# A change to a kernel

A Trainium2 kernel in raw Bass for eight cores. Each change is traced through the code before it is run; then its result is given, and at the end why.

## The inputs

From the reference program:

~~~python
kernel_name = 'mk_recurrent_d1_jaxref_2048_3717c6'
~~~

The reference program's inputs, by name, type and shape, before any split over the cores:

~~~text
L0_attn_x: float32 [4, 4096, 2048]
L0_attn_nu_log: float32 [256]
L0_attn_theta_log: float32 [256]
L0_attn_B_re: float32 [256, 2048]
L0_attn_B_im: float32 [256, 2048]
L0_attn_C_re: float32 [2048, 256]
L0_attn_C_im: float32 [2048, 256]
L0_attn_D: float32 [2048]
L0_ffn_w_router: float32 [2048]
L0_ffn_b_router: float32 []
L0_ffn_norm1_w: float32 [2048]
L0_ffn_wv: float32 [2048, 2048]
L0_ffn_bv: float32 [2048]
L0_ffn_wo: float32 [2048, 2048]
L0_ffn_norm2_w: float32 [2048]
L0_ffn_w_gate: float32 [2048, 5632]
L0_ffn_w_up: float32 [2048, 5632]
L0_ffn_w_down: float32 [5632, 2048]
~~~

## The kernel

This version passes the check below. Parts that the changes do not touch are left out, as marked.

~~~python
import numpy as np
import contextlib
import concourse.bass as bass
import concourse.mybir as mybir
from concourse.bass_utils import run_bass_kernel_spmd
F32 = mybir.dt.float32
BF16 = mybir.dt.bfloat16
U8 = mybir.dt.uint8
AL = mybir.AluOpType
AF = mybir.ActivationFunctionType
D = 2048
NK = 16
T = 2048
TS = 1024
NSUB = 2
FFC = 44
NG = 2
NR = 5
NWT = 32 + 2 * FFC + 3 * NK
L = 512
NCH = T // L
INV_D = float(np.float32(1.0 / D))
TWOPI = float(np.float32(2 * np.pi))
PI = float(np.pi)
C_NU, C_TH, C_MAG, C_COS, C_SIN = 0, 2, 4, 6, 8
C_S1, C_S2 = 10, 12
C_SW = 14
C_GR, C_GIM = 16, 18
C_BS = 20
C_T1, C_GAM = 24, 26
C_WR, C_WI = 28, 30
STARTS = [4, 7, 10, 12, 14, 16, 19, 21]
def stream_tile(w):
    if w < 64:
        return w % 32
    return 32 + (w - 64) % (NWT - 32)
def w_p3(s, e):
    return 32 * s + e
def w_p4(s, d):
    return 32 * s + NK + d
def w_p5(s, j):
    return 64 + (NWT - 32) * s + 2 * j
def w_p6(s, d):
    return 64 + (NWT - 32) * s + 2 * FFC + 3 * d
def unit_bank(u):
    return [0, 1, 2, 3, 6, 4, 5][u % 7] if u < 32 else (u - 32) % 6
def unit_ahead(u):
    return max(w for w in range(u) if unit_bank(w) == unit_bank(u))
DVE_CAST = [2, 5, 8, 11, 14]
NCA = NK - len(DVE_CAST)
def act_casts(k):
    return k + 1 - dve_casts(k)
def dve_casts(k):
    return len([t for t in DVE_CAST if t <= k])
def gu_pair(s, n):
    return n % 3 if s == 0 else (n + 2) % 4
def dn_bank(d):
    return 4 if d % 2 == 0 else 0
def xh_no(s, d):
    if s == 0:
        return d if d < 8 else None
    return None if 4 <= d < 10 else 8 + d if d < 4 else 2 + d
def hsq_no(s, d):
    return NK + NK * s + d
def st_tiles(e):
    return [e] if e < 4 else [2 * e - 4, 2 * e - 3] if e < 10 else []
def nb_tiles(j):
    return range(0) if j < 1 or j > 10 else range(4 * j - 4, 4 * j) if j < 3 else range(3 * j - 1, 3 * j + 2)
R_START = 24
def u_units(c):
    return 2 * c
def build_nc():
    nc = bass.Bass("TRN2", target_bir_lowering=False)
    xT = nc.dram_tensor("xT", [D, T], F32, kind="ExternalInput")
    xNB = nc.dram_tensor("xNB", [D, T], F32, kind="ExternalInput")
    xTok = nc.dram_tensor("xTok", [TS, D], F32, kind="ExternalInput")
    xNBTok = nc.dram_tensor("xNBTok", [T, D], F32, kind="ExternalInput")
    wst = nc.dram_tensor("wst", [NWT, 128, 2048], F32, kind="ExternalInput")
    Bcat = nc.dram_tensor("Bcat", [128, NK * 512], F32, kind="ExternalInput")
    vparams = nc.dram_tensor("vparams", [128, 64], F32, kind="ExternalInput")
    router_w = nc.dram_tensor("router_w", [128, 16], F32, kind="ExternalInput")
    lru_in = nc.dram_tensor("lru_in", [128, 4], F32, kind="ExternalInput")
    brouter = nc.dram_tensor("brouter", [128, 1], F32, kind="ExternalInput")
    cmask = nc.dram_tensor("cmask", [128, 1], F32, kind="ExternalInput")
    out_d = nc.dram_tensor("out", [D, T], F32, kind="ExternalOutput")
    hsp = nc.dram_tensor("hspill", [D, T], F32)
    rowsp = nc.dram_tensor("rowspill", [3, TS], F32)
    nbrow = nc.dram_tensor("nbrow", [2 * NCH, L], F32)
    m_bc = nc.alloc_sbuf_tensor("m_bc", [128, T], F32)
    r_bc = nc.alloc_sbuf_tensor("r_bc", [128, T], F32)
    rr1_bc = nc.alloc_sbuf_tensor("rr1_bc", [128, T], F32)
    mask_bc = nc.alloc_sbuf_tensor("mask_bc", [128, T], U8)
    Hbf = nc.alloc_sbuf_tensor("Hbf", [128, 4 * T], BF16)
    vp = nc.alloc_sbuf_tensor("vp", [128, 64], F32)
    small = nc.alloc_sbuf_tensor("small", [128, 32], F32)
    ones_f = nc.alloc_sbuf_tensor("ones_f", [128, 128], F32)
    ones_bf = nc.alloc_sbuf_tensor("ones_bf", [128, 128], BF16)
    negones_bf = nc.alloc_sbuf_tensor("negones_bf", [128, 1], BF16)
    cmask_sb = nc.alloc_sbuf_tensor("cmask_sb", [128, 1], F32)
    br_sb = nc.alloc_sbuf_tensor("br_sb", [128, 1], F32)
    sw_sb = nc.alloc_sbuf_tensor("sw_sb", [128, 16], F32)
    tm = nc.alloc_sbuf_tensor("tm", [128, 80], F32)
    sw_t = nc.alloc_sbuf_tensor("sw_t", [128, 16], F32)
    arena = nc.alloc_sbuf_tensor("arena", [128, 164 * 256], F32)
    arena_bf = arena.ap().bitcast(BF16)
    def arF(off_kb, cols):
        return arena[:, off_kb * 256:off_kb * 256 + cols]
    def arB(off_kb, cols):
        return arena_bf[:, off_kb * 512:off_kb * 512 + cols]
    ps = [nc.alloc_psum_tensor("ps%d" % i, [128, 512], F32) for i in range(8)]
# ... lines 111 to 140 left out
    nbst = arF(22, 12 * 32)
    nbtm = [tm[:, 8 * c:8 * c + 8] for c in range(NCH)]
    st1, mv1 = arF(104, 12 * NK), arF(108, 16)
    nbm, nbr = arF(136, L), arF(138, L)
    xc_buf = [0, 1, 0, 1, 0, 0, 0, 0]
    xc_use = [1, 1, 2, 2, 3, 4, 5, 6]
    es = contextlib.ExitStack()
    def sem(name):
        return es.enter_context(nc.semaphore(name))
    vp_in = sem("vp_in")
    small_in = sem("small_in")
    x0_in = [sem("x0_in%d" % i) for i in range(NK)]
    xl_in = [sem("xl_in%d" % i) for i in range(6)]
    rt_in = [sem("rt_in0"), sem("rt_in1")]
# ... lines 155 to 157 left out
    h6_in = [sem("h6_in0"), sem("h6_in1")]
    w_in = [sem("w_in%d" % i) for i in range(NR)]
    b_in = sem("b_in")
    xc_in = [[sem("xc_in%d%d" % (b, i)) for i in range(4)] for b in range(2)]
# ... lines 162 to 173 left out
    sm_mm = sem("sm_mm")
    m_rdy = sem("m_rdy")
    row_cp = sem("row_cp")
    tm_var = sem("tm_var")
    tm_root = sem("tm_root")
    w1_set = sem("w1_set")
    c_mm = sem("c_mm")
    c_rd = sem("c_rd")
    var_rdy = sem("var_rdy")
    rr_dve = sem("rr_dve")
# ... lines 184 to 197 left out
    hsq_rdy = sem("hsq_rdy")
    hsq_mm = sem("hsq_mm")
    rms_dve = sem("rms_dve")
    rms_rdy = sem("rms_rdy")
# ... lines 202 to 206 left out
    nb_acc = sem("nb_acc")
    nrow_out = sem("nrow_out")
    nb_in = sem("nb_in")
    nb_free = sem("nb_free")
    u_mm = sem("u_mm")
    u_ev = sem("u_ev")
    nb_var = sem("nb_var")
    nb_root = sem("nb_root")
    h_made = sem("h_made")
    g_mm = sem("g_mm")
# ... lines 217 to 224 left out
    def smc(c, w=1):
        return small[:, c:c + w]
    def o_tile(s, d):
        if xh_no(s, d) is None:
            return x0[d] if s == 0 else xl[(2 * NK + d - 4) % 6]
        return xh[xh_no(s, d) % 4]
    def spill_sem(s, d):
        if xh_no(s, d) is None:
            return (spilled_x0, 128) if s == 0 else (spilled_xl[d - 4], 16)
        return spilled[xh_no(s, d) % 4], 16 * (xh_no(s, d) // 4 + 1)
    def tensor(E):
        def weights(w):
            E.wait_ge(w_in[w % NR], 16 * (w // NR + 1))
            return ring[w % NR]
        def square_sum(n, bank, first, last):
            E.wait_ge(hsq_rdy, n + 1)
            for q in range(2):
                mm = E.matmul(ps[bank + q][:, :], ones_bf[:, :], hsq[n % 2][:, q * 512:(q + 1) * 512],
                              start=first, stop=last)
            mm.then_inc(hsq_mm, 1)
        def x_sum():
            E.wait_ge(acc_rdy, 1)
            for q in range(2):
                E.matmul(ps[6 + q][:, :], ones_f[:, :], accS[:, q * 512:(q + 1) * 512],
                         start=True, stop=True).then_inc(sm_mm, 1)
        def u_pair(c, pr):
            buf = xc[xc_buf[c]]
            E.wait_ge(u_ev, u_units(c) + pr)
            for i in range(2):
                for k in range(NK):
                    if i == 0 and k % 4 == 0:
                        E.wait_ge(xc_in[xc_buf[c]][k // 4], 16 * xc_use[c])
                    p = k * 512 + (pr + 2 * i) * 128
                    mm = E.matmul(ps[6 + i][:, :], bcat[:, p:p + 128], buf[:, k * L:(k + 1) * L],
                                  start=k == 0, stop=k == NK - 1)
            mm.then_inc(u_mm, 1)
        def b_sums():
            E.wait_ge(b_in, 16)
            for pl in range(4):
                for k in range(NK):
                    p = k * 512 + pl * 128
                    mm = E.matmul(ps[6][:, pl:pl + 1], bcat[:, p:p + 128], negones_bf[:, :],
                                  start=k == 0, stop=k == NK - 1)
            mm.then_inc(bs_mm, 1)
        def c_sum(e, wt):
            for k in range(NK):
                mm = E.matmul(ps[7][:, 2 * e:2 * e + 2], wt[:, k * 128:(k + 1) * 128], w1n[:, 2 * k:2 * k + 2],
                              start=k == 0, stop=k == NK - 1)
            mm.then_inc(c_mm, 1)
        E.wait_ge(ones_set, 1)
        E.wait_ge(w1_set, 1)
        first = [weights(w_p3(0, e)) for e in range(2)]
        for e in range(2):
            c_sum(e, first[e])
        for k in range(NK):
            if k in DVE_CAST:
                E.wait_ge(h1_dve, dve_casts(k))
            else:
                E.wait_ge(h1_rdy, act_casts(k))
            for u in range(4):
                mm = E.matmul(ps[unit_bank(u)][:, :], first[u // 2][:, k * 128:(k + 1) * 128],
                              h1_pl[k][:, u % 2 * 512:(u % 2 + 1) * 512], start=k == 0, stop=k == NK - 1)
                if k == NK - 1:
                    mm.then_inc(p_mm, 1)
            square_sum(k, 4, k == 0, k == NK - 1)
        E.wait_ge(c_rd, 2)
        x_sum()
        for s in range(NSUB):
            for e in range(2 if s == 0 else 0, NK):
                wt = weights(w_p3(s, e))
                if s == 0:
                    if e == 2:
                        E.wait_ge(m_rdy, 1)
                    E.wait_ge(c_rd, e)
                    c_sum(e, wt)
                for q in range(2):
                    u = 64 * s + 2 * e + q
                    if u in (5, 6):
                        E.wait_ge(var_rdy, u - 4)
                    elif u >= 7:
                        E.wait_ge(p_ev, unit_ahead(u) + 1)
                    for k in range(NK):
                        if s == 1 and e == 0 and q == 0:
                            E.wait_ge(h1_rdy, NCA + k + 1)
                        mm = E.matmul(ps[unit_bank(u)][:, :], wt[:, k * 128:(k + 1) * 128],
                                      h1_pl[k][:, q * 512:(q + 1) * 512], start=k == 0, stop=k == NK - 1)
                    mm.then_inc(p_mm, 1)
                if s == 1 and e < 2:
                    square_sum(hsq_no(0, NK - 2 + e), 6, False, e == 1)
            for d in range(NK):
                wt = weights(w_p4(s, d))
                for q in range(2):
                    u = 64 * s + 32 + 2 * d + q
                    E.wait_ge(p_ev, unit_ahead(u) + 1)
                    for e in range(NK):
                        if d == 0:
                            E.wait_ge(v_rdy, 32 * s + 2 * e + q + 1)
                        mm = E.matmul(ps[unit_bank(u)][:, :], wt[:, e * 128:(e + 1) * 128],
                                      v_pl[e][:, q * 512:(q + 1) * 512], start=e == 0, stop=e == NK - 1)
                    mm.then_inc(p_mm, 1)
                if d >= 2:
                    if d == 2 and s == 0:
                        E.wait_ge(p_ev, 32)
                    elif d == 2:
                        E.wait_ge(rms_dve, 1)
                    square_sum(hsq_no(s, d - 2), 6, d == 2, False)
        for s in range(NSUB):
            for j in range(FFC):
                wg = weights(w_p5(s, j))
                if j == 0:
                    E.wait_ge(h2_rdy, NK * (s + 1))
# ... lines 336 to 352 left out
                if s == 0 and j == 0:
                    square_sum(hsq_no(1, NK - 2), 6, False, False)
                    square_sum(hsq_no(1, NK - 1), 6, False, True)
                if s == 0 and j == 2:
                    E.wait_ge(rms_dve, 2)
                    b_sums()
                if s == 0 and j == STARTS[0]:
                    E.wait_ge(bs_ev, 1)
                if s == 0 and j - 1 in STARTS:
                    u_pair(STARTS.index(j - 1), 1)
                if s == 0 and j == R_START:
                    E.wait_ge(u_ev, u_units(2 * NCH))
                    E.wait_ge(w_sum, 1)
                    E.matmul(ps[6][:, 0:1], ones_f[:, :], sw_t[:, 0:1], start=True, stop=True).then_inc(s2_mm, 1)
                if s == 0 and j - R_START - NK in (0, 1):
# ... lines 368 to 373 left out
                    mm.then_inc(r_mm, 1)
                wu = weights(w_p5(s, j) + 1)
                for q in range(2):
                    bank = 2 * gu_pair(s, 2 * j + q) + 1
# ... lines 378 to 380 left out
                    mm.then_inc(up_mm, 1)
                if s == 0 and j in STARTS:
                    u_pair(STARTS.index(j), 0)
            for d in range(NK):
                b0 = dn_bank(d)
                for q in range(2):
# ... lines 387 to 392 left out
                    if s == 0 and d == 0:
                        E.wait_ge(u_ev, u_units(2 * NCH))
                    for t in range(3):
                        wd = weights(w_p6(s, d) + t)
# ... lines 397 to 411 left out
    def vector(E):
        def decay_part(step):
            E.wait_ge(act_set, [1, 2, 4, 5][step])
            if step == 0:
                E.tensor_single_scalar(smc(C_S2, 2), smc(C_S2, 2), 0.0, AL.max)
                E.drain()
                E.tensor_tensor(smc(C_MAG, 2), smc(C_S2, 2), smc(C_S1, 2), AL.add).then_inc(dve_set, 1)
            elif step == 1:
                E.tensor_tensor(smc(C_GAM, 2), smc(C_MAG, 2), smc(C_MAG, 2), AL.mult)
                E.drain()
                E.tensor_scalar(smc(C_GAM, 2), smc(C_GAM, 2), -1.0, 1.0, AL.mult, AL.add)
                E.drain()
                E.tensor_single_scalar(smc(C_GAM, 2), smc(C_GAM, 2), 0.0, AL.max).then_inc(dve_set, 1)
            elif step == 2:
                for i in range(8):
                    E.tensor_single_scalar(smc(C_S2, 2), smc(C_S1, 2), PI, AL.is_gt)
                    E.drain()
                    E.scalar_tensor_tensor(smc(C_S1, 2), smc(C_S2, 2), -TWOPI, smc(C_S1, 2), AL.mult, AL.add)
                    E.drain()
                E.sem_inc(dve_set, 1)
            else:
                E.tensor_tensor(smc(C_COS, 2), smc(C_S2, 2), smc(C_S2, 2), AL.mult)
                E.drain()
                E.tensor_scalar(smc(C_COS, 2), smc(C_COS, 2), -2.0, 1.0, AL.mult, AL.add)
                E.drain()
        def mean_of_first():
            for q in range(2):
                cc = q * 512
                E.wait_ge(sm_mm, q + 1)
                mm = E.tensor_single_scalar(m_bc[:, cc:cc + 512], ps[6 + q][:, :], INV_D, AL.mult)
            mm.then_inc(m_rdy, 1)
            E.drain()
        def norms_of_first():
            for q in range(2):
                cs = slice(q * 512, (q + 1) * 512)
                E.tensor_tensor(rowQ[:, cs], m_bc[:, cs], m_bc[:, cs], AL.mult)
                E.drain()
                if q == 0:
                    E.wait_ge(hsq_mm, NK)
                E.scalar_tensor_tensor(r_bc[:, cs], ps[4 + q][:, :], INV_D, rowQ[:, cs],
                                       AL.mult, AL.subtract).then_inc(var_rdy, 1)
                E.drain()
                E.tensor_scalar(rr1_bc[:, cs], r_bc[:, cs], 1.0 + 1e-6, 1e-11, AL.mult, AL.add)
                E.drain()
                E.reciprocal(rr1_bc[:, cs], rr1_bc[:, cs]).then_inc(rr_dve, 1)
        def scale_of_first():
            for q in range(2):
                cs = slice(q * 512, (q + 1) * 512)
                E.tensor_single_scalar(r_bc[:, cs], r_bc[:, cs], 1e-5, AL.add)
            E.drain()
            for q in range(2):
                cs = slice(q * 512, (q + 1) * 512)
                E.reciprocal(r_bc[:, cs], r_bc[:, cs]).then_inc(r_dve, 1)
        def c_read(e):
            E.wait_ge(c_mm, max(e + 1, 2))
            E.tensor_copy(cpair, ps[7][:, 2 * e:2 * e + 2]).then_inc(c_rd, 1)
            E.drain()
            E.tensor_tensor(negc[:, e:e + 1], cpair[:, 0:1], cpair[:, 1:2], AL.add)
            E.drain()
        var, t0, rv = tm[:, 24:32], tm[:, 32:40], tm[:, 48:56]
        rc, rc2 = tm[:, 56:64], tm[:, 64:72]
        def token_var():
            for i in range(8):
                E.bn_aggr(mv1[:, 2 * i:2 * i + 2], st1[:, 24 * i:24 * i + 24])
            E.drain()
            E.tensor_copy(tm[:, 72:80], mv1[:, 0:16:2])
            E.tensor_copy(var, mv1[:, 1:16:2])
            E.drain()
            E.tensor_single_scalar(t0, var, 1e-5, AL.add)
            E.drain()
            E.reciprocal(rc, t0)
            E.drain()
            E.tensor_tensor(rv, var, rc, AL.mult)
            E.drain()
            E.tensor_single_scalar(rv, rv, 1e-6, AL.add)
            E.drain()
            E.reciprocal(t0, rv)
            E.drain()
            E.tensor_tensor(rc2, t0, rc, AL.mult).then_inc(tm_var, 1)
        def router_acc(t):
            k, acc = t % NK, xh[2 + t // NK]
            E.wait_ge(rt_in[t % 2], 16 * (t // 2 + 1))
            if k == 0:
                E.tensor_single_scalar(acc, xh[t % 2], sw_sb[:, 0:1], AL.mult).then_inc(rt_acc, 1)
            else:
                E.scalar_tensor_tensor(acc, xh[t % 2], sw_sb[:, k:k + 1], acc, AL.mult, AL.add).then_inc(rt_acc, 1)
            E.drain()
# ... lines 499 to 512 left out
        def h1_sub(k):
            n = NK + k
            E.wait_ge(xl_in[n % 6], 16 * (n // 6 + 1))
            E.tensor_tensor(xl[n % 6], xl[n % 6], m_bc[:, TS:2 * TS], AL.subtract).then_inc(xl_sub, 1)
        def rms_of(s):
            E.wait_ge(hsq_mm, hsq_no(s, NK))
            for q in range(2):
                E.tensor_scalar(rms2[s][:, q * 512:(q + 1) * 512], ps[6 + q][:, :], INV_D, 1e-6, AL.mult, AL.add)
            E.drain()
            E.reciprocal(rms2[s][:, 0:512], rms2[s][:, 0:512])
            E.reciprocal(rms2[s][:, 512:1024], rms2[s][:, 512:1024])
            E.drain().then_inc(rms_dve, 1)
        def h2_scale(s, i):
            if s == 1:
                E.wait_ge(hr_in[2], 16 * (i + 1))
                E.tensor_tensor(hr1, hr1, rms2[1], AL.mult).then_inc(h2_tt, 1)
                return
            buf = hr0[i % 2]
            src = x0[NK - 1 - i] if i < 8 else buf
            if i >= 8:
                E.wait_ge(hr_in[i % 2], 16 * ((i - 8) // 2 + 1))
            elif i >= 2:
                E.wait_ge(h2_rdy, i - 1)
            E.tensor_tensor(buf, src, rms2[0], AL.mult).then_inc(h2_tt, 1)
# ... lines 537 to 570 left out
        def chunk_turn():
            a, b, c, d = tab[:, re_end], tab[:, im_end], tab[:, re_one], tab[:, im_one]
            E.tensor_tensor(smc(C_WR, 2), a, c, AL.mult)
            E.tensor_tensor(smc(C_S1, 2), b, d, AL.mult)
            E.tensor_tensor(smc(C_WI, 2), a, d, AL.mult)
            E.tensor_tensor(smc(C_S2, 2), b, c, AL.mult)
            E.drain()
            E.tensor_tensor(smc(C_WR, 2), smc(C_WR, 2), smc(C_S1, 2), AL.subtract)
            E.tensor_tensor(smc(C_WI, 2), smc(C_WI, 2), smc(C_S2, 2), AL.add)
            E.drain()
            E.tensor_single_scalar(smc(C_WI, 2), smc(C_WI, 2), -1.0, AL.mult)
            E.drain()
        def token_sums(out, tile):
            E.bn_stats(out[:, 0:6], tile[:, 0:512])
            return E.bn_stats(out[:, 6:12], tile[:, 512:1024])
        def nb_var_of(c):
            E.drain()
            for i in range(4):
                E.bn_aggr(tm[:, 32 + 2 * i:34 + 2 * i], nbst[:, 96 * c + 24 * i:96 * c + 24 * i + 24])
            E.drain()
            E.tensor_copy(nbtm[c][:, 0:4], tm[:, 32:40:2])
            E.tensor_single_scalar(nbtm[c][:, 4:8], tm[:, 33:40:2], 1e-5, AL.add)
            E.drain()
            E.reciprocal(nbtm[c][:, 4:8], nbtm[c][:, 4:8])
            E.drain().then_inc(nb_var, 1)
        def u_out(c, g):
            E.wait_ge(u_mm, u_units(c) + g + 1)
            if c < NCH and g == 0:
                E.wait_ge(nb_in, 32 * (c + 1))
            cc = (c % NCH) * L
            mb, rb = (nbm, nbr) if c < NCH else (m_bc[:, cc:cc + L], r_bc[:, cc:cc + L])
            E.scalar_tensor_tensor(upl[2 * g], mb, smc(C_BS + 2 * g), ps[6][:, :], AL.mult, AL.add)
            E.scalar_tensor_tensor(upl[2 * g + 1], mb, smc(C_BS + 2 * g + 1), ps[7][:, :],
# ... lines 604 to 606 left out
            mm = E.tensor_tensor(upl[2 * g + 1], upl[2 * g + 1], rb, AL.mult)
            if c < NCH and g == 1:
                mm.then_inc(nb_free, 1)
            E.drain()
        def turn(g):
            ur, ui, cr, ci = upl[2 * g], upl[2 * g + 1], cpl[2 * g], cpl[2 * g + 1]
            E.tensor_tensor(pT[0], ur, Rre[g], AL.mult)
            E.tensor_tensor(cr, ui, Rim[g], AL.mult)
            E.tensor_tensor(pT[1], ur, Rim[g], AL.mult)
            E.tensor_tensor(ci, ui, Rre[g], AL.mult)
            E.drain()
            E.tensor_tensor(cr, pT[0], cr, AL.subtract)
            E.tensor_tensor(ci, pT[1], ci, AL.add)
            E.drain()
        def scan(c):
            for i in range(4):
                E.tensor_tensor_scan(upl[i], smc(C_MAG + i // 2).broadcast_to([128, L]), cpl[i],
                                     0.0 if c == 0 else smc((C_GR, C_GIM)[i % 2] + i // 2), AL.mult, AL.add)
            E.drain()
            if c == 2 * NCH - 1:
                return
            gr, gi = up_all[:, re_end], up_all[:, im_end]
# ... lines 629 to 635 left out
            E.drain()
            if c == NCH - 1:
                E.tensor_single_scalar(smc(C_GR, 2), smc(C_GR, 2), cmask_sb[:, 0:1], AL.mult)
                E.tensor_single_scalar(smc(C_GIM, 2), smc(C_GIM, 2), cmask_sb[:, 0:1], AL.mult)
                E.drain()
        def turn_back(c, g):
            gr, gi = upl[2 * g], upl[2 * g + 1]
            cc = (c % NCH) * L
            hr = Hbf[:, 2 * g * T + cc:2 * g * T + cc + L]
            hi = Hbf[:, (2 * g + 1) * T + cc:(2 * g + 1) * T + cc + L]
# ... lines 646 to 662 left out
        for k in range(NK):
            E.wait_ge(x0_in[k], 16)
            if k in DVE_CAST:
                E.tensor_single_scalar(h1_pl[k], x0[k], vp[:, 16 + k:17 + k], AL.mult).then_inc(h1_dve, 1)
# ... lines 667 to 674 left out
        for s in range(NSUB):
            c0 = s * TS
            for e in range(NK):
# ... lines 678 to 683 left out
                    u = 64 * s + 2 * e + q
                    cc = c0 + q * 512
                    E.wait_ge(p_mm, u + 1)
                    if n >= 2:
                        E.wait_ge(v_rdy, n - 1)
                    if s == 0:
                        E.scalar_tensor_tensor(t5[q], m_bc[:, cc:cc + 512], negc[:, e:e + 1],
                                               ps[unit_bank(u)][:, :], AL.mult, AL.add)
                        E.drain()
                        if e == 0:
                            E.wait_ge(rr_rdy, q + 1)
                        E.tensor_tensor(t5[q], t5[q], rr1_bc[:, cc:cc + 512], AL.mult).then_inc(p_ev, 1)
                    else:
                        E.tensor_tensor(t5[q], ps[unit_bank(u)][:, :], rr1_bc[:, cc:cc + 512],
                                        AL.mult).then_inc(p_ev, 1)
                if s == 0:
                    for t in st_tiles(e):
                        E.wait_ge(xl_in[t % 6], 16 * (t // 6 + 1))
                        token_sums(st1[:, 12 * t:12 * t + 12], xl[t % 6]).then_inc(st_acc, 1)
                    if e == 10:
                        E.drain()
                        token_var()
                    if e == 4:
                        scale_of_first()
                    if e in (6, 8, 10, 12):
                        decay_part(e // 2 - 3)
                if s == 1 and e == 2:
                    rms_of(0)
                    E.wait_ge(rms_rdy, 1)
                if s == 1 and e >= 4:
                    h2_scale(0, e - 4)
                if s == 1 and e >= 3:
                    for t in range(2 * (e - 3), 2 * (e - 2)) if e < 6 else [e]:
                        table_level(t)
            for d in range(NK):
                u = 64 * s + 32 + 2 * d
                if s == 0 and d == 1:
                    E.wait_ge(bc_in, 16)
                xt = o_tile(s, d)
                n = xh_no(s, d)
                if s == 0 and d == 0:
                    E.wait_ge(r_rdy, 2)
                if n is not None:
                    E.wait_ge(xh_in[n % 4], 16 * (n // 4 + 1))
                elif s == 1:
# ... lines 729 to 746 left out
        for s in range(NSUB):
            c0 = s * TS
            for j in range(FFC):
# ... lines 750 to 752 left out
                for q in range(2):
# ... lines 754 to 756 left out
                    E.tensor_tensor(ff_pl[j][:, q * 512:(q + 1) * 512], t5[q],
                                    ps[2 * gu_pair(s, 2 * j + q) + 1][:, :], AL.mult).then_inc(ff_rdy, 1)
                    if s == 0 and q == 0 and j - 1 in STARTS:
                        turn(1)
                    if s == 0 and q == 0 and j - 2 in STARTS[NCH:]:
                        turn_back(STARTS.index(j - 2), 0)
                if s == 0 and j == 0:
                    rms_of(1)
                if s == 0 and j == 2:
# ... lines 766 to 768 left out
                    E.drain().then_inc(bs_ev, 1)
                if s == 0 and j - 1 in STARTS:
                    scan(STARTS.index(j - 1))
                if s == 0 and j - 2 in STARTS[NCH:]:
                    turn_back(STARTS.index(j - 2), 1)
                    if j - 2 == STARTS[-1]:
                        E.sem_inc(h_made, 1)
                if s == 0 and j == R_START - 1:
# ... lines 777 to 791 left out
                for n in nb_tiles(j) if s == 0 else []:
                    E.wait_ge(nbt_in[n % 2], 16 * (n // 2 + 1))
                    token_sums(nbst[:, 12 * n:12 * n + 12], nbt[n % 2]).then_inc(nb_acc, 1)
                    if n % 8 == 7:
                        nb_var_of(n // 8)
                if s == 0 and j in STARTS:
                    u_out(STARTS.index(j), 0)
                    turn(0)
                    u_out(STARTS.index(j), 1)
            for d in range(NK):
                b0 = dn_bank(d)
# ... lines 803 to 834 left out
    def scalar(E):
        def decay_part(step):
            if step == 0:
                E.activation(smc(C_S1, 2), smc(C_NU, 2), AF.Abs)
                E.drain()
                E.activation(smc(C_S1, 2), smc(C_S1, 2), AF.Exp, bias=0.0, scale=-1.0)
                E.drain()
                E.activation(smc(C_S1, 2), smc(C_S1, 2), AF.Ln, bias=1.0, scale=1.0)
                E.copy(smc(C_S2, 2), smc(C_NU, 2))
                E.drain().then_inc(act_set, 1)
            elif step == 1:
                E.wait_ge(dve_set, 1)
                E.activation(smc(C_MAG, 2), smc(C_MAG, 2), AF.Exp, bias=0.0, scale=1.0)
                E.drain()
                E.activation(smc(C_MAG, 2), smc(C_MAG, 2), AF.Exp, bias=0.0, scale=-1.0).then_inc(act_set, 1)
                E.activation(smc(C_TH, 2), smc(C_TH, 2), AF.Exp, bias=0.0, scale=1.0)
                E.drain()
            elif step == 2:
                E.wait_ge(dve_set, 2)
                E.activation(smc(C_GAM, 2), smc(C_GAM, 2), AF.Sqrt, bias=0.0, scale=1.0).then_inc(act_set, 1)
                E.copy(smc(C_S1, 2), smc(C_TH, 2)).then_inc(act_set, 1)
            else:
                E.wait_ge(dve_set, 3)
                E.activation(smc(C_SIN, 2), smc(C_S1, 2), AF.Sin, bias=0.0, scale=1.0)
                E.activation(smc(C_S2, 2), smc(C_S1, 2), AF.Sin, bias=0.0, scale=0.5)
                E.drain().then_inc(act_set, 1)
        def square(n, src):
            if n >= 2:
                E.wait_ge(hsq_mm, n - 1)
            E.activation(hsq[n % 2], src, AF.Square, bias=0.0, scale=1.0).then_inc(hsq_rdy, 1)
        def rows_out(row, bank):
            E.copy(row[0:1, 0:512], ps[bank][0:1, :])
            E.copy(row[0:1, 512:1024], ps[bank + 1][0:1, :]).then_inc(row_cp, 1)
        def token_root():
            E.wait_ge(tm_var, 1)
            E.activation(tm[:, 56:72], tm[:, 56:72], AF.Sqrt, bias=0.0, scale=1.0).then_inc(tm_root, 1)
        def h1_scale(s, k):
            if s == 1:
                E.wait_ge(xl_sub, k + 1)
                E.wait_ge(p_mm, 32)
            E.activation(h1_pl[k], x0[k] if s == 0 else xl[(NK + k) % 6], AF.Identity, bias=0.0,
                         scale=vp[:, 16 + k:16 + k + 1]).then_inc(h1_rdy, 1)
        def hr_load(s, i):
            if s == 0:
                k = NK - 1 - i
                E.wait_ge(*spill_sem(0, k))
                E.wait_ge(h2_rdy, i - 1)
                E.dma_start(out=hr0[i % 2], in_=hsp[k * 128:(k + 1) * 128, 0:TS]).then_inc(hr_in[i % 2], 16)
            else:
                E.wait_ge(*spill_sem(1, i))
                E.wait_ge(h2_rdy, NK + i)
                E.dma_start(out=hr1, in_=hsp[i * 128:(i + 1) * 128, TS:2 * TS]).then_inc(hr_in[2], 16)
        def h2_cast(s, i):
            n = NK * s + i
            k = NK - 1 - i if s == 0 else i
            if s == 0 and i == 0:
                E.wait_ge(spilled_x0, 128)
            E.wait_ge(h2_tt, n + 1)
            E.activation(h2_pl[k], hr0[i % 2] if s == 0 else hr1, AF.Identity, bias=0.0,
                         scale=vp[:, 32 + k:32 + k + 1]).then_inc(h2_rdy, 1)
        E.wait_ge(vp_in, 16)
        for k in range(NK):
            E.wait_ge(x0_in[k], 16)
            if k not in DVE_CAST:
                h1_scale(0, k)
            square(k, x0[k])
        for q in range(2):
            cs = slice(q * 512, (q + 1) * 512)
            E.wait_ge(rr_dve, q + 1)
            E.activation(rr1_bc[:, cs], rr1_bc[:, cs], AF.Sqrt, bias=0.0, scale=1.0).then_inc(rr_rdy, 1)
        for s in range(NSUB):
            for e in range(NK):
                for q in range(2):
                    u = 64 * s + 2 * e + q
                    E.wait_ge(p_ev, u + 1)
                    E.activation(v_pl[e][:, q * 512:(q + 1) * 512], t5[q], AF.Identity,
                                 bias=vp[:, 48 + e:48 + e + 1], scale=1.0).then_inc(v_rdy, 1)
                if s == 0:
                    if e == 10:
                        token_root()
                    if e == 5:
                        for q in range(2):
                            cs = slice(q * 512, (q + 1) * 512)
                            E.wait_ge(r_dve, q + 1)
                            E.activation(r_bc[:, cs], r_bc[:, cs], AF.Sqrt, bias=0.0, scale=1.0).then_inc(r_rdy, 1)
                        E.wait_ge(small_in, 64)
                    if e in (6, 8, 10, 12):
                        decay_part(e // 2 - 3)
                if s == 1 and e == 2:
                    E.wait_ge(rms_dve, 1)
                    E.activation(rms2[0], rms2[0], AF.Sqrt, bias=0.0, scale=1.0).then_inc(rms_rdy, 1)
                if s == 1 and e >= 4:
                    h2_cast(0, e - 4)
                    if e >= 10:
                        hr_load(0, e - 2)
            for d in range(NK):
                E.wait_ge(p_ev, 64 * s + 32 + 2 * d + 2)
                square(hsq_no(s, d), o_tile(s, d))
                if s == 0 and d >= 1:
                    h1_scale(1, d - 1)
                    if d == NK - 1:
                        h1_scale(1, d)
                if s == 1 and d < 4:
                    h2_cast(0, 12 + d)
                    if d < 2:
                        hr_load(0, 14 + d)
        for s in range(NSUB):
            for j in range(FFC):
                for q in range(2):
                    n = 2 * FFC * s + 2 * j + q
                    E.wait_ge(g_mm, n + 1)
                    if j >= 1:
                        E.wait_ge(ff_rdy, n - 1)
                    elif s == 1:
                        E.wait_ge(ep_done, 31 + q)
                    E.activation(t5[q], ps[2 * gu_pair(s, 2 * j + q)][:, :], AF.Silu, bias=0.0,
                                 scale=1.0).then_inc(silu_rdy, 1)
                if s == 0 and j == 0:
                    E.wait_ge(rms_dve, 2)
                    E.activation(rms2[1], rms2[1], AF.Sqrt, bias=0.0, scale=1.0).then_inc(rms_rdy, 1)
                for n in nb_tiles(j) if s == 0 else []:
                    if n % 8 == 7:
                        rt = nbtm[n // 8][:, 4:8]
                        E.wait_ge(nb_var, n // 8 + 1)
                        E.activation(rt, rt, AF.Sqrt, bias=0.0, scale=1.0).then_inc(nb_root, 1)
            if s == 0:
                hr_load(1, 0)
            for d in range(NK):
                if s == 0 and d >= 1 and d <= 8:
                    h2_cast(1, 2 * (d - 1))
                    hr_load(1, 2 * (d - 1) + 1)
                for q in range(2):
                    E.wait_ge(sel_rdy, 32 * s + 2 * d + q + 1)
                    E.activation(gx[q], gx[q], AF.Silu, bias=0.0, scale=1.0).then_inc(g_rdy, 1)
                if s == 0 and d >= 1 and d <= 8:
                    h2_cast(1, 2 * (d - 1) + 1)
                    if d < 8:
                        hr_load(1, 2 * d)
    def sync(E):
        def rows_of(t, k, s):
            return t[k * 128:(k + 1) * 128, s * TS:(s + 1) * TS]
        def xl_load(n):
            if n >= NK + 6:
                E.wait_ge(h1_rdy, NCA + n - 5 - NK)
            elif n >= 6:
                E.wait_ge(st_acc, n - 5)
            elif n >= 2:
                E.wait_ge(h1_rdy, act_casts(NK - 1))
                E.wait_ge(h1_dve, dve_casts(NK - 1))
                E.wait_ge(hsq_rdy, NK)
                E.wait_ge(acc_rdy, 1)
            if n < NK:
                src = xTok.ap().rearrange("(p j) d -> p j d", j=8)[:, n // 2, n % 2 * 1024:(n % 2 + 1) * 1024]
            else:
                src = rows_of(xT, n % NK if n < 2 * NK else n - 2 * NK + 4, 1)
            E.dma_start(out=xl[n % 6], in_=src).then_inc(xl_in[n % 6], 16)
        def xh_load(s, d):
            n = xh_no(s, d)
            if n >= 4:
                prev = [(t, k) for t in range(2) for k in range(NK) if xh_no(t, k) == n - 4][0]
                E.wait_ge(spilled[n % 4], 16 * (n // 4))
                E.wait_ge(hsq_rdy, hsq_no(*prev) + 1)
            E.dma_start(out=xh[n % 4], in_=rows_of(xT, d, s)).then_inc(xh_in[n % 4], 16)
        def to_rows():
            E.wait_ge(tm_root, 1)
            for i in range(3):
                E.dma_start(out=rowsp[i].rearrange("(p j) -> p j", j=8),
                            in_=tm[:, 56 + 8 * i:64 + 8 * i]).then_inc(row_out, 16)
            E.wait_ge(row_out, 48)
            E.dma_start(out=m_bc[:, TS:2 * TS], in_=rowsp[2:3, :].broadcast_to([128, TS])).then_inc(bc_in, 16)
            E.wait_ge(bc_in, 16)
            E.dma_start(out=rr1_bc[:, TS:2 * TS], in_=rowsp[1:2, :].broadcast_to([128, TS])).then_inc(bc_in, 16)
            E.dma_start(out=r_bc[:, TS:2 * TS], in_=rowsp[0:1, :].broadcast_to([128, TS])).then_inc(bc_in, 16)
        E.dma_start(out=vp[:, :], in_=vparams.ap()).then_inc(vp_in, 16)
        for k in range(NK):
            E.dma_start(out=x0[k], in_=rows_of(xT, k, 0)).then_inc(x0_in[k], 16)
        for n in range(2):
            xl_load(n)
        E.dma_start(out=small[:, 0:4], in_=lru_in.ap()).then_inc(small_in, 16)
        E.dma_start(out=sw_sb[:, :], in_=router_w.ap()).then_inc(small_in, 16)
        E.dma_start(out=br_sb[:, :], in_=brouter.ap()).then_inc(small_in, 16)
        E.dma_start(out=cmask_sb[:, :], in_=cmask.ap()).then_inc(small_in, 16)
        for d in range(3):
            xh_load(0, d)
        for n in range(2, NK + 6):
            xl_load(n)
        to_rows()
        for s in range(NSUB):
            for d in range(NK):
                if s == 0 and d < 5:
                    xh_load(0, d + 3)
                elif s == 0 and d < 8:
                    xh_load(1, d - 5)
                elif s == 1 and d == 0:
                    xh_load(1, 3)
                elif s == 1 and (2 <= d < 6 or 11 <= d < 13):
                    xh_load(1, d + 8 if d < 6 else d + 3)
                if s == 1 or d < 8:
                    E.wait_ge(p_ev, 64 * s + 32 + 2 * d + 2)
                    E.dma_start(out=rows_of(hsp, d, s), in_=o_tile(s, d)).then_inc(spill_sem(s, d)[0], 16)
                if s == 0 and 1 <= d < NK - 5:
                    xl_load(NK + d + 5)
            if s == 0:
                E.wait_ge(p_ev, 64)
                for d in range(NK - 1, 7, -1):
                    E.dma_start(out=rows_of(hsp, d, s), in_=x0[d]).then_inc(spilled_x0, 16)
                for n in range(2 * NK, 2 * NK + 6):
                    xl_load(n)
        def nb_to_rows(c):
            E.wait_ge(nb_root, c + 1)
            for i in range(2):
                E.dma_start(out=nbrow[2 * c + i].rearrange("(p j) -> p j", j=4),
                            in_=nbtm[c][:, 4 * i:4 * i + 4]).then_inc(nrow_out, 16)
        def nb_to_all(c):
            E.wait_ge(nrow_out, 32 * (c + 1))
            if c >= 1:
                E.wait_ge(nb_free, c)
            for i, to in enumerate((nbm, nbr)):
                E.dma_start(out=to, in_=nbrow[2 * c + i:2 * c + i + 1, :].broadcast_to([128, L])).then_inc(nb_in, 16)
        def x6_load(s, d):
            if NK * s + d >= 2:
                E.wait_ge(ep_done, 2 * (NK * s + d - 2) + 2)
            E.dma_start(out=xh[d % 2], in_=rows_of(xT, d, s)).then_inc(x6_in[d % 2], 16)
        def h6_load(s, d):
            n = NK * s + d
            if n >= 2:
                E.wait_ge(stored[d % 2], 16 * (n // 2))
            E.dma_start(out=xh[2 + d % 2], in_=rows_of(hsp, d, s)).then_inc(h6_in[d % 2], 16)
        E.wait_ge(p_mm, 128)
        E.wait_ge(hsq_mm, hsq_no(1, NK))
        for n in range(8 * NCH):
            if n >= 2:
                E.wait_ge(nb_acc, n - 1)
            E.dma_start(out=nbt[n % 2], in_=xNBTok[n // 8 * L:(n // 8 + 1) * L, :].rearrange(
                "(p j) d -> p j d", j=4)[:, n % 8 // 2, n % 2 * 1024:(n % 2 + 1) * 1024]).then_inc(nbt_in[n % 2], 16)
            if n % 8 == 1 and n > 8:
                nb_to_rows(n // 8 - 1)
            if n % 8 == 4 and n > 8:
                nb_to_all(n // 8 - 1)
        nb_to_rows(NCH - 1)
        nb_to_all(NCH - 1)
        E.wait_ge(u_mm, u_units(2 * NCH))
        for d in range(NK):
            E.wait_ge(*spill_sem(0, d))
            E.wait_ge(*spill_sem(1, d))
        for t in range(2 * NK):
            if t >= 2:
                E.wait_ge(rt_acc, t - 1)
            E.dma_start(out=xh[t % 2], in_=rows_of(xT, t % NK, t // NK)).then_inc(rt_in[t % 2], 16)
        E.wait_ge(rt_acc, 2 * NK)
        E.wait_ge(r_mm, 2)
        for n in range(2):
            x6_load(0, n)
            h6_load(0, n)
        for n in range(2 * NK):
            s, d = n // NK, n % NK
            E.wait_ge(ep_done, 2 * n + 2)
            E.dma_start(out=rows_of(out_d, d, s), in_=xh[2 + d % 2]).then_inc(stored[d % 2], 16)
            if n + 2 < 2 * NK:
                x6_load((n + 2) // NK, (n + 2) % NK)
# ... lines 1095 to 1097 left out
    def gpsimd(E):
        def b_load():
            E.wait_ge(p_mm, 96)
            E.dma_start(out=bcat, in_=Bcat.ap()).then_inc(b_in, 16)
        def chunk_load(c):
            buf = xc[xc_buf[c]].rearrange("p (k t) -> p k t", k=NK)
            src = (xNB if c < NCH else xT).ap().rearrange("(k p) t -> p k t", p=128)
            if c == 0:
                for d in range(12, 16):
                    E.wait_ge(*spill_sem(1, d))
                E.wait_ge(hsq_rdy, hsq_no(1, NK))
            elif c == 1:
                E.wait_ge(h2_rdy, NK)
                E.wait_ge(hsq_rdy, hsq_no(1, NK))
                for d in range(4, 10):
                    E.wait_ge(*spill_sem(1, d))
            elif c < 5:
                E.wait_ge(u_mm, u_units(c - 1))
            else:
                E.wait_ge(u_mm, u_units(c))
            cc = (c % NCH) * L
            for i in range(4):
                E.dma_start(out=buf[:, 4 * i:4 * i + 4, :],
                            in_=src[:, 4 * i:4 * i + 4, cc:cc + L]).then_inc(xc_in[xc_buf[c]][i], 16)
        for w in range(64 + 2 * (NWT - 32)):
            if 2 <= w < NR:
                E.wait_ge(x0_in[4 * w - 1], 16)
            if w >= NR:
                used = w - NR
                i = (used - 64) % (NWT - 32)
                s = (used - 64) // (NWT - 32)
                if used < 64:
                    E.wait_ge(p_mm, 2 * used + 2)
                elif i < 2 * FFC:
                    E.wait_ge(up_mm if i % 2 else g_mm, 2 * (FFC * s + i // 2) + 2)
                else:
                    d, t = (i - 2 * FFC) // 3, (i - 2 * FFC) % 3
                    E.wait_ge(dn_mm, 6 * (NK * s + d) + 3 + t + 1)
                if used == w_p4(1, 14):
                    b_load()
                if used == w_p5(0, 0):
                    chunk_load(0)
                if used == w_p5(0, 2):
                    chunk_load(1)
                for c in range(2, 2 * NCH):
                    if used == w_p5(0, STARTS[c - 2 if c < 5 else c - 1] + 1) + 1:
                        chunk_load(c)
            E.dma_start(out=ring[w % NR], in_=wst[stream_tile(w)]).then_inc(w_in[w % NR], 16)
    with nc.Block() as block:
        block.tensor(tensor)
        block.vector(vector)
        block.scalar(scalar)
        block.sync(sync)
        block.gpsimd(gpsimd)
    es.close()
    return nc
_CACHE = {}
def _pack_inputs(inputs):
    f32 = np.float32
    x = np.asarray(inputs["L0_attn_x"], f32)
    wv = np.asarray(inputs["L0_ffn_wv"], f32)
    wo = np.asarray(inputs["L0_ffn_wo"], f32)
# ... lines 1160 to 1178 left out
    def col16(v):
        return np.ascontiguousarray(np.asarray(v, f32).reshape(NK, 128).T)
# ... lines 1181 to 1204 left out
def kernel(**inputs):
    in_maps = _pack_inputs(inputs)
    if "nc" not in _CACHE:
        _CACHE["nc"] = build_nc()
    nc = _CACHE["nc"]
    res = run_bass_kernel_spmd(nc, in_maps, core_ids=list(range(8)))
    out = np.empty((4, 4096, D), np.float32)
    for c in range(8):
        b, half = c // 2, c % 2
        out[b, half * T:(half + 1) * T, :] = res.results[c]["out"].T
    return out
~~~

## The check

Each version is built for the chip and then run in the instruction-level simulator with its race detector on. The run must end, and the outputs must be finite and agree with the reference within bounds. A version can fail by a data race, a semaphore race, a deadlock, NaN or inf, wrong values, a read of memory that it has not written, or a refusal by the build. The simulator fills memory that was never written with NaN and refuses most reads of bytes that still belong to an earlier tile.

## Change 1, to the kernel above

~~~diff
--- before.py
+++ after.py
@@ -29,7 +29,7 @@
 C_BS = 20
 C_T1, C_GAM = 24, 26
 C_WR, C_WI = 28, 30
-STARTS = [4, 7, 10, 12, 14, 16, 19, 21]
+STARTS = [5, 8, 10, 12, 14, 16, 19, 21]
 def stream_tile(w):
     if w < 64:
         return w % 32
@@ -63,9 +63,10 @@
 def hsq_no(s, d):
     return NK + NK * s + d
 def st_tiles(e):
-    return [e] if e < 4 else [2 * e - 4, 2 * e - 3] if e < 10 else []
+    return [] if e < 3 or e > 12 else [e - 3] if e < 7 else [2 * e - 10, 2 * e - 9]
+NB_TILES = [0, 3, 3, 3, 4, 1, 2, 5, 3, 3, 5]
 def nb_tiles(j):
-    return range(0) if j < 1 or j > 10 else range(4 * j - 4, 4 * j) if j < 3 else range(3 * j - 1, 3 * j + 2)
+    return range(sum(NB_TILES[:j]), sum(NB_TILES[:j + 1]))
 R_START = 24
 def u_units(c):
     return 2 * c
@@ -292,11 +293,8 @@
         for s in range(NSUB):
             for e in range(2 if s == 0 else 0, NK):
                 wt = weights(w_p3(s, e))
-                if s == 0:
-                    if e == 2:
-                        E.wait_ge(m_rdy, 1)
-                    E.wait_ge(c_rd, e)
-                    c_sum(e, wt)
+                if s == 0 and e == 2:
+                    E.wait_ge(m_rdy, 1)
                 for q in range(2):
                     u = 64 * s + 2 * e + q
                     if u in (5, 6):
@@ -309,6 +307,10 @@
                         mm = E.matmul(ps[unit_bank(u)][:, :], wt[:, k * 128:(k + 1) * 128],
                                       h1_pl[k][:, q * 512:(q + 1) * 512], start=k == 0, stop=k == NK - 1)
                     mm.then_inc(p_mm, 1)
+                    if s == 0 and q == 0:
+                        if e >= 4:
+                            E.wait_ge(c_rd, e)
+                        c_sum(e, wt)
                 if s == 1 and e < 2:
                     square_sum(hsq_no(0, NK - 2 + e), 6, False, e == 1)
             for d in range(NK):
@@ -463,7 +465,7 @@
                 cs = slice(q * 512, (q + 1) * 512)
                 E.reciprocal(r_bc[:, cs], r_bc[:, cs]).then_inc(r_dve, 1)
         def c_read(e):
-            E.wait_ge(c_mm, max(e + 1, 2))
+            E.wait_ge(c_mm, 2 if e < 2 else max(e + 1, 4))
             E.tensor_copy(cpair, ps[7][:, 2 * e:2 * e + 2]).then_inc(c_rd, 1)
             E.drain()
             E.tensor_tensor(negc[:, e:e + 1], cpair[:, 0:1], cpair[:, 1:2], AL.add)
@@ -700,13 +702,13 @@
                     for t in st_tiles(e):
                         E.wait_ge(xl_in[t % 6], 16 * (t // 6 + 1))
                         token_sums(st1[:, 12 * t:12 * t + 12], xl[t % 6]).then_inc(st_acc, 1)
-                    if e == 10:
+                    if e in (4, 6, 8, 10):
+                        decay_part(e // 2 - 2)
+                    if e == 13:
+                        scale_of_first()
+                    if e == 13:
                         E.drain()
                         token_var()
-                    if e == 4:
-                        scale_of_first()
-                    if e in (6, 8, 10, 12):
-                        decay_part(e // 2 - 3)
                 if s == 1 and e == 2:
                     rms_of(0)
                     E.wait_ge(rms_rdy, 1)
@@ -874,6 +876,19 @@
                 E.wait_ge(p_mm, 32)
             E.activation(h1_pl[k], x0[k] if s == 0 else xl[(NK + k) % 6], AF.Identity, bias=0.0,
                          scale=vp[:, 16 + k:16 + k + 1]).then_inc(h1_rdy, 1)
+        def nb_to_rows(c):
+            E.wait_ge(nb_root, c + 1)
+            for i in range(2):
+                E.dma_start(out=nbrow[2 * c + i].rearrange("(p j) -> p j", j=4),
+                            in_=nbtm[c][:, 4 * i:4 * i + 4]).then_inc(nrow_out, 16)
+        def nb_to_all(c):
+            E.wait_ge(nrow_out, 32 * (c + 1))
+            if c == 0:
+                E.wait_ge(hsq_mm, hsq_no(1, NK))
+            else:
+                E.wait_ge(nb_free, c)
+            for i, to in enumerate((nbm, nbr)):
+                E.dma_start(out=to, in_=nbrow[2 * c + i:2 * c + i + 1, :].broadcast_to([128, L])).then_inc(nb_in, 16)
         def hr_load(s, i):
             if s == 0:
                 k = NK - 1 - i
@@ -910,16 +925,17 @@
                     E.activation(v_pl[e][:, q * 512:(q + 1) * 512], t5[q], AF.Identity,
                                  bias=vp[:, 48 + e:48 + e + 1], scale=1.0).then_inc(v_rdy, 1)
                 if s == 0:
-                    if e == 10:
+                    if e == 4:
+                        E.wait_ge(small_in, 64)
+                    if e in (4, 6, 8, 10):
+                        decay_part(e // 2 - 2)
+                    if e == 13:
                         token_root()
-                    if e == 5:
+                    if e == 14:
                         for q in range(2):
                             cs = slice(q * 512, (q + 1) * 512)
                             E.wait_ge(r_dve, q + 1)
                             E.activation(r_bc[:, cs], r_bc[:, cs], AF.Sqrt, bias=0.0, scale=1.0).then_inc(r_rdy, 1)
-                        E.wait_ge(small_in, 64)
-                    if e in (6, 8, 10, 12):
-                        decay_part(e // 2 - 3)
                 if s == 1 and e == 2:
                     E.wait_ge(rms_dve, 1)
                     E.activation(rms2[0], rms2[0], AF.Sqrt, bias=0.0, scale=1.0).then_inc(rms_rdy, 1)
@@ -957,6 +973,9 @@
                         rt = nbtm[n // 8][:, 4:8]
                         E.wait_ge(nb_var, n // 8 + 1)
                         E.activation(rt, rt, AF.Sqrt, bias=0.0, scale=1.0).then_inc(nb_root, 1)
+                        nb_to_rows(n // 8)
+                if s == 0 and j in STARTS[:NCH]:
+                    nb_to_all(STARTS.index(j))
             if s == 0:
                 hr_load(1, 0)
             for d in range(NK):
@@ -1008,16 +1027,18 @@
         E.dma_start(out=vp[:, :], in_=vparams.ap()).then_inc(vp_in, 16)
         for k in range(NK):
             E.dma_start(out=x0[k], in_=rows_of(xT, k, 0)).then_inc(x0_in[k], 16)
+        E.wait_ge(w_in[3], 16)
         for n in range(2):
             xl_load(n)
         E.dma_start(out=small[:, 0:4], in_=lru_in.ap()).then_inc(small_in, 16)
         E.dma_start(out=sw_sb[:, :], in_=router_w.ap()).then_inc(small_in, 16)
         E.dma_start(out=br_sb[:, :], in_=brouter.ap()).then_inc(small_in, 16)
         E.dma_start(out=cmask_sb[:, :], in_=cmask.ap()).then_inc(small_in, 16)
-        for d in range(3):
-            xh_load(0, d)
+        E.wait_ge(w_in[4], 16)
         for n in range(2, NK + 6):
             xl_load(n)
+            if 12 <= n < 15:
+                xh_load(0, n - 12)
         to_rows()
         for s in range(NSUB):
             for d in range(NK):
@@ -1040,17 +1061,6 @@
                     E.dma_start(out=rows_of(hsp, d, s), in_=x0[d]).then_inc(spilled_x0, 16)
                 for n in range(2 * NK, 2 * NK + 6):
                     xl_load(n)
-        def nb_to_rows(c):
-            E.wait_ge(nb_root, c + 1)
-            for i in range(2):
-                E.dma_start(out=nbrow[2 * c + i].rearrange("(p j) -> p j", j=4),
-                            in_=nbtm[c][:, 4 * i:4 * i + 4]).then_inc(nrow_out, 16)
-        def nb_to_all(c):
-            E.wait_ge(nrow_out, 32 * (c + 1))
-            if c >= 1:
-                E.wait_ge(nb_free, c)
-            for i, to in enumerate((nbm, nbr)):
-                E.dma_start(out=to, in_=nbrow[2 * c + i:2 * c + i + 1, :].broadcast_to([128, L])).then_inc(nb_in, 16)
         def x6_load(s, d):
             if NK * s + d >= 2:
                 E.wait_ge(ep_done, 2 * (NK * s + d - 2) + 2)
@@ -1061,18 +1071,11 @@
                 E.wait_ge(stored[d % 2], 16 * (n // 2))
             E.dma_start(out=xh[2 + d % 2], in_=rows_of(hsp, d, s)).then_inc(h6_in[d % 2], 16)
         E.wait_ge(p_mm, 128)
-        E.wait_ge(hsq_mm, hsq_no(1, NK))
         for n in range(8 * NCH):
             if n >= 2:
                 E.wait_ge(nb_acc, n - 1)
             E.dma_start(out=nbt[n % 2], in_=xNBTok[n // 8 * L:(n // 8 + 1) * L, :].rearrange(
                 "(p j) d -> p j d", j=4)[:, n % 8 // 2, n % 2 * 1024:(n % 2 + 1) * 1024]).then_inc(nbt_in[n % 2], 16)
-            if n % 8 == 1 and n > 8:
-                nb_to_rows(n // 8 - 1)
-            if n % 8 == 4 and n > 8:
-                nb_to_all(n // 8 - 1)
-        nb_to_rows(NCH - 1)
-        nb_to_all(NCH - 1)
         E.wait_ge(u_mm, u_units(2 * NCH))
         for d in range(NK):
             E.wait_ge(*spill_sem(0, d))
@@ -1121,7 +1124,7 @@
                             in_=src[:, 4 * i:4 * i + 4, cc:cc + L]).then_inc(xc_in[xc_buf[c]][i], 16)
         for w in range(64 + 2 * (NWT - 32)):
             if 2 <= w < NR:
-                E.wait_ge(x0_in[4 * w - 1], 16)
+                E.wait_ge(x0_in[[7, 11, 14][w - 2]], 16)
             if w >= NR:
                 used = w - NR
                 i = (used - 64) % (NWT - 32)
@@ -1135,9 +1138,9 @@
                     E.wait_ge(dn_mm, 6 * (NK * s + d) + 3 + t + 1)
                 if used == w_p4(1, 14):
                     b_load()
-                if used == w_p5(0, 0):
+                if used == w_p5(0, 1):
                     chunk_load(0)
-                if used == w_p5(0, 2):
+                if used == w_p5(0, 4):
                     chunk_load(1)
                 for c in range(2, 2 * NCH):
                     if used == w_p5(0, STARTS[c - 2 if c < 5 else c - 1] + 1) + 1:
~~~

### Trace

1. Hunks in order.
 - `STARTS` begins 5, 8 instead of 4, 7.
 - `st_tiles` and `nb_tiles` are rescheduled (`st1`, `xl`, `nbst`, `nbt`).
 - `c_sum` moves behind the first unit of each e (`ps[7]`, `c_mm`, `c_rd`), and `c_read` gets new thresholds.
 - Vector `decay_part` moves to e = 4, 6, 8, 10. `scale_of_first` and `token_var` move to 13.
 - Scalar gets matching moves: `token_root` at 13, the `r_bc` root at 14.
 - `nb_to_rows` and `nb_to_all` move from sync to scalar (`nrow_out`, `nb_in`, `nbrow`, `nbm`, `nbr`).
 - Sync waits on `w_in[3]` and `w_in[4]`, loads `xh` later and loses its wait `hsq_mm` 48.
 - Gpsimd's early ring waits and the sites of `chunk_load(0)` and `chunk_load(1)` shift.

2. Tile coverage. `NB_TILES` sums to 32. The ranges are j=1: 0–2, j=2: 3–5, j=3: 6–8, j=4: 9–12, j=5: 13, j=6: 14–15, j=7: 16–20, j=8: 21–23, j=9: 24–26, j=10: 27–31; a later j gives an empty range. The tiles with n % 8 == 7 are 7, 15, 23, 31, at j = 3, 6, 8, 10. `st_tiles` gives e=3: 0 up to e=6: 3, then e=7: 4, 5 up to e=12: 14, 15. All 16 tiles precede `token_var` at 13.

3. Can the delayed `c_sum` clobber or starve `ps[7]`? The loads and the two early sums end with `c_rd` 2, then `x_sum` uses bank 7, and e=2 waits for `m_rdy`. `c_sum(2)` and `c_sum(3)` then run without a `c_rd` wait, but `c_read(2)` waits for `c_mm` 4, so no read overlaps them. At e=4 the queue waits for `c_rd` 4. `c_read(4)` needs `c_mm` 5, and e=5 waits for `c_rd` 5. Bank 7 has one user at a time.
 For a deadlock, unit 6 waits only for `var_rdy` 2 before `c_sum(3)`. Unit 8 uses bank 1 and needs `p_ev` 2. In general unit 2e needs `p_ev` 2e−6, which vector reaches without `c_sum(e)`. The call sites of `c_read` are partly left out; the printed waits show no cycle.

4. Decay and roots. Scalar waits for `small_in` 64 at e=4 before `decay_part(0)`, and vector's step waits for `act_set`. Steps alternate at the same e on both engines, so the chain closes. `r_dve` at vector e=13 feeds scalar e=14, and vector's wait for `r_rdy` 2 comes at d=0. `tm_var` and `tm_root` are both at e=13 and `to_rows` follows. `st1` now lives to e=13; the arena lines that could alias it are left out.

5. Sync loads. `w_in[3]` reaches 16 after w=3, which gpsimd issues after `x0_in[11]`; all `x0` loads come before sync's wait. Loads 8 and 9 to those semaphores need `p_mm` 8 and 10, after tensor itself waited for 16. `xl_load(12)` waits for `st_acc` 7 and `xl_load(21)` for 16, which vector reaches at e=12 with nothing needed from the later loads. `xh_load` is only later, and vector's P4 waits for `xh_in`. No hang.

6. Chunk timing. `chunk_load(0)` at used 66 and `chunk_load(1)` at 72 precede c=2 at 64 + 2·6 + 1 = 77. At 77 `u_mm` 2 is needed; `u_pair(0, 1)` runs at j=6 ahead of the `up_mm` that used 77 awaits. `u_pair(1, 0)` is at j=8. Order is kept.

7. Scalar as the owner of the row DMAs. Is there a cycle? `nb_to_all(1)` at j=8 waits for `nb_free` 1, from vector's `u_out(0, 1)` at j=5. Vector's tiles for j=8 come before its `u_out(1, 0)`, so `nb_var` 3 arrives without `nb_in` 64. At j=10 the same holds with `nb_var` 4 and `nb_free` 2. `nb_to_all(0)` waits for `hsq_mm` 48, which tensor gives at j=0. No cycle.

8. Is every `nrow_out` wait unambiguous? Scalar's sequence is:
 - j=3: `nb_to_rows(0)`, two DMAs, total due 32.
 - j=5: `nb_to_all(0)`, wait 32. Only 32 can have been posted, so this is sound.
 - j=6: `nb_to_rows(1)`, total due 64.
 - j=8: tile 23 is in `nb_tiles(8)`, so `nb_to_rows(2)` issues first, making the total due 96. Then `if s == 0 and j in STARTS[:NCH]` runs `nb_to_all(1)` with `E.wait_ge(nrow_out, 32 * (c + 1))`, that is 64.
 - j=10: tile 31 makes `nb_to_rows(3)` issue, total due 128, then `nb_to_all(2)` waits for 96.
 - j=12: `nb_to_all(3)` waits for 128, the whole count.
 At j=8 up to 96 increments are in flight for a wait of 64. Completions of the chunk 2 rows can stand in for missing ones of chunk 1.

9. Does something order the chunk 1 row DMAs before the chunk 2 ones are issued? Between them scalar waits for `nb_var` 3, `nb_root` 3, `g_mm` and `ff_rdy`; none follows from completion of a chunk 1 row DMA. The last `nrow_out` wait before that issue is 32. Sharing the ACT queue is no answer: the Trainium skill's DMA page says completion is not FIFO per issuing engine and warns that with two DMAs in flight on one semaphore a wait can pass before the earlier one has landed. In the code before, sync issued rows(c) at n%8 == 1, waited in all(c) at n%8 == 4, and only then issued rows(c+1), so each count was exact. The move to scalar loses that alternation.

10. Consequence. The broadcast of `nbrow[2]` and `nbrow[3]` into `nbm` and `nbr` may read rows not yet landed, so the DRAM read is unordered as well. The first fault is the wait met by different increments.

11. Other places. `nb_in` stays exact, since each pair is issued only after `nb_free` of the previous chunk, which vector gives after its wait for `nb_in`. `nbm` keeps the `hsq_mm` 48 wait. The `nbt` loads now lack it; the address of `nbt` is left out, so an overlap with `hsq` cannot be judged.

12. Weighing. Schedules and counts in steps 2–6 close. Step 8 holds on every build, because program order on scalar puts rows(2) before all(1), and a race detector does not need the bad timing to see the ambiguous wait. The data race on `nbrow` follows from it and ranks second. The forecast is a semaphore race on `nrow_out` at j=8.

Verdict before the run: it fails with a semaphore race (chance of passing: 7 in 100).

### Result

The version failed with a semaphore race.

~~~text
SemaphoreRace: Activation (I-16609) waits for semaphore $207 nrow_out >= 64, which can be met by Activation (I-16590) (incremented it to 48), Activation (I-16591) (incremented it to 64) and also by Activation (I-16607) (incremented it to 80), Activation (I-16608) (incremented it to 96): on hardware the wait may pass after either.
~~~

## Trying a fix

Step 8 of the trace found this fault: at j=8 scalar issues `nb_to_rows(2)`, the adds to 80 and 96, before `nb_to_all(1)` waits for `nrow_out` 64, meant for chunk 1's adds to 48 and 64. The repair must put that wait ahead of the issue; j=10 has the same slip with 96 and 128.

~~~diff
--- before.py
+++ after.py
@@ -969,4 +969,6 @@
                     E.wait_ge(rms_dve, 2)
                     E.activation(rms2[1], rms2[1], AF.Sqrt, bias=0.0, scale=1.0).then_inc(rms_rdy, 1)
+                if s == 0 and j in STARTS[:NCH]:
+                    nb_to_all(STARTS.index(j))
                 for n in nb_tiles(j) if s == 0 else []:
                     if n % 8 == 7:
@@ -975,6 +977,4 @@
                         E.activation(rt, rt, AF.Sqrt, bias=0.0, scale=1.0).then_inc(nb_root, 1)
                         nb_to_rows(n // 8)
-                if s == 0 and j in STARTS[:NCH]:
-                    nb_to_all(STARTS.index(j))
             if s == 0:
                 hr_load(1, 0)
~~~

Scalar's order becomes rows 0, all 0, rows 1, all 1, rows 2, all 2, rows 3, all 3, so every `nrow_out` wait asks for all that has been issued. The moved waits need `nb_free` 1 and 2, which vector gives after its j=5 and j=8 work without needing the later `nb_root`, so no cycle appears. No semaphore or space is added. What remains is a hidden fault, such as `nbt` overlapping `hsq` in left-out lines. Chance of passing: 88 in 100.

The patched version passed the check.

The pass confirms that the moved wait ends the ambiguity at j=8; the slip at j=10, which the failing run did not name, was not tested alone, and the patched version was not run on a chip. The patch cures the fault and gives up only the overlap of chunk c+1's root and row DMAs with chunk c's waits. "The repair must put that wait ahead of the issue" is too strong: separate semaphores for alternate chunks would also make the counts exact.

## Why change 1 failed

The rule that decides the case is in the Trainium skill's DMA page: DMAs in flight on one semaphore can fill each other's count, so a total identifies a chunk only when the later chunk's adds are ordered after the wait for that total, or after the adds that the wait counts. Here the adds to 80 and 96 are ordered after neither. Before the change `sync` kept to this, with each chunk's rows issued only after the wait for the previous chunk's. A chip could be harmed: the broadcast may read stale `nbrow` rows. That was not run.

The trace in hindsight. The forecast before the run was right, and steps 8 and 9 decided it: the first gives the counts, and the second shows that no wait between the two issues covers chunk 1's rows.

Step 8 has one false phrase: "up to 96 increments are in flight". The wait of 32 at j=5 already saw chunk 0, so 64 can be in flight at j=8, and 96 is the total due.

The second fault of step 10, the unordered read of `nbrow`, did not show in the patched version, where the wait before that read is exact. The patched version keeps the schedules of steps 2 to 6, so in the simulator their no-hang findings hold; of step 7 it changes only the order of the two helpers inside one j, and it does not hang either.

Its `nbt` loads also lack the `hsq_mm` wait, and it passed, so the doubt of step 11 did not become a fault in the simulator. Steps 3, 4 and 11 touched left-out lines and said so.

To carry over. When DMA issues and their cumulative waits move to another engine's loop, list the issues and waits in that engine's program order and check that each later chunk's DMA on the same semaphore is issued after the earlier chunk's wait, or after something else that follows the completion of the earlier chunk's DMAs.
